# A change to a kernel

A Trainium2 kernel in Tile for eight cores. Each change is traced through the code before it is run; then its result is given, and at the end why.

## The inputs

From the reference program:

~~~python
kernel_name = 'mk_conv_preact_d1_conv_nchw256_54c41c'
~~~

The reference program's inputs, by name, type and shape, before any split over the cores:

~~~text
x: bfloat16 [64, 256, 28, 28]
L0_conv_M: bfloat16 [256, 256, 3, 3]
L0_conv_Z: bfloat16 [8, 256, 256, 3, 3]
L0_conv_alpha: bfloat16 [256, 1, 1]
L0_conv_rv: bfloat16 [1, 8]
~~~

## The kernel

This version passes the check below.

~~~python
import ml_dtypes
import numpy as np
from concourse import mybir
from concourse.libnrt import PhysicalAddress, logical_to_physical_core_id
from concourse.replica_groups import get_dma_mask_from_physical
CORES = ("core_a", "core_b", "hbm")
BF = mybir.dt.bfloat16
F32 = mybir.dt.float32
F16 = mybir.dt.float16
ALU = mybir.AluOpType
ACT = mybir.ActivationFunctionType
AX = mybir.AxisListType
GROUPS = [list(range(8))]
SLOTS = 12
GROUP, LAG = 6, 3
ROUNDS = 32
CREDITS = -(-(ROUNDS - SLOTS) // GROUP)
Q = 392
NI = 8
HW = 784
T = 14
W = 28
ORDER = (0, 3, 1, 2)
def input_shard_spec():
    return {
        "x": (CORES, None, None, None),
        "L0_conv_M": (CORES, None, None, None),
        "L0_conv_Z": (None, CORES, None, None, None),
    }
def _tables():
    p = np.arange(96)[:, None]
    c = np.zeros((96, 41), np.float32)
    c[:, 0:32] = p % 32 == np.arange(32)
    c[:, 32:40] = p // 32 == np.arange(8) % 3
    c[64:96, 40] = 1.0
    p = np.arange(128)[:, None]
    g = np.where(p // 8 == np.arange(128) // 8, -1.0, 0.0)
    return c, g.astype(ml_dtypes.bfloat16)
def kernel(tc, ins, outs):
    nc = tc.nc
    x, M, Z = ins["x"], ins["L0_conv_M"], ins["L0_conv_Z"]
    alpha, rv = ins["L0_conv_alpha"], ins["L0_conv_rv"]
    out = outs[0]
    tab_d, neg_d = (nc.inline_tensor(t, name=f"table{k}") for k, t in enumerate(_tables()))
    from contextlib import ExitStack
    with ExitStack() as st:
        const = st.enter_context(tc.sbuf_pool(name="const", bufs=1))
        upool = st.enter_context(tc.sbuf_pool(name="u", bufs=3))
        rpool = st.enter_context(tc.sbuf_pool(name="r", bufs=2))
        tmp = st.enter_context(tc.sbuf_pool(name="tmp", bufs=2))
        opool = st.enter_context(tc.sbuf_pool(name="o", bufs=3))
        psum = st.enter_context(tc.psum_pool(name="ps", bufs=4))
        zt = [const.tile([96, 3, 1152], BF, name=f"zt{ic}") for ic in range(2)]
        xt = [const.tile([128, 2, HW], BF, name=f"x{i}") for i in range(NI)]
        tab = const.tile([96, 41], F32, name="tab")
        neg32 = const.tile([128, 128], F32, name="neg32")
        neg = const.tile([128, 128], BF, name="neg")
        rvb = const.tile([96, 8], BF, name="rvb")
        pk = const.tile([96, 9], F32, name="pk")
        coef = const.tile([96, 3], F32, name="coef")
        rsel = const.tile([96, 3, 32], BF, name="rsel")
        al_b = const.tile([128, 2], BF, name="al_b")
        al = const.tile([128, 2], F32, name="al")
        nal = const.tile([128, 2], F32, name="nal")
        zero = const.tile([128, 512], BF, name="zero")
        gate = const.tile([1, 2], BF, name="gate")
        sg0 = const.tile([128, 1], BF, name="sg0")
        PAIRS = ((0, 3), (1, 2))
        g1 = [const.tile([128, 32, 3], BF, name=f"g1_{ic}") for ic in range(2)]
        gsum = [const.tile([128, 32, 3], BF, name=f"gsum{ic}") for ic in range(2)]
        wmine = [[const.tile([128, 32, 6], BF, name=f"wm{ic}{k}") for k in range(2)] for ic in range(2)]
        wall = [[const.tile([128, 256, 6], BF, name=f"wall{ic}{k}") for k in range(2)] for ic in range(2)]
        slots = [const.tile([128, 7, Q], BF, name=f"slot{k}")
                 for k in range(SLOTS)]
        zf = Z.rearrange("k o i a b -> (k o) (i a b)")
        mf = M.rearrange("o i a b -> o (i a b)")
        def load_x(eng, i):
            eng.dma_start(xt[i][:], x[i].rearrange("(h p) a b -> p h (a b)", p=128))
        st.enter_context(tc.manual_schedule())
        nc.vector.memset(zero[:], 0.0)
        nc.scalar.dma_start(tab[:], tab_d[:])
        for ic in range(2):
            cols = slice(ic * 1152, ic * 1152 + 1152)
            nc.sync.dma_start(zt[ic][:, 0:2, :], zf[0:192, cols].rearrange("(g p) f -> p g f", p=96))
            if ic == 0:
                nc.sync.dma_start(rvb[:], rv[0:1, :].to_broadcast([96, 8]))
            nc.sync.dma_start(zt[ic][0:64, 2, :], zf[192:256, cols])
            nc.sync.dma_start(zt[ic][64:96, 2, :], mf[:, cols])
        nc.sync.dma_start(neg[:], neg_d[:])
        for ic in range(2):
            nc.sync.dma_start(xt[0][:, ic, :], x[0, 128 * ic:128 * ic + 128].rearrange("p a b -> p (a b)"))
        load_x(nc.sync, 1)
        with nc.allow_non_contiguous_dma(reason="two values per partition"):
            nc.sync.dma_start(al_b[:], alpha.rearrange("(h p) a b -> p (h a b)", p=128))
        cc = st.enter_context(tc.collective(
            replica_groups=GROUPS, shared_outs=[w[:] for half in wall for w in half] + [s[:] for s in slots],
            sems=4 + SLOTS + CREDITS))
        nc.scalar.activation(sg0[:], zero[:, 0:1], ACT.Sign)
        warm = psum.tile([128, 512], F32, name="warm", tag="A")
        def keep_warm(n):
            for _ in range(n):
                nc.tensor.matmul(warm[:], zero[:, 0:128], zero[:], start=True, stop=True)
        keep_warm(8)
        nc.vector.tensor_copy(pk[:, 8:9], tab[:, 40:41])
        nc.vector.tensor_tensor(pk[:, 0:8], rvb[:], tab[:, 32:40], op=ALU.mult)
        nc.vector.tensor_reduce(coef[:], pk[:].rearrange("p (g b) -> p g b", b=3), axis=AX.X, op=ALU.add)
        nc.vector.tensor_tensor(rsel[:], tab[:, 0:32].unsqueeze(1).to_broadcast([96, 3, 32]),
                                coef[:].unsqueeze(2).to_broadcast([96, 3, 32]), op=ALU.mult)
        nc.gpsimd.tensor_copy(neg32[:], neg[:])
        def weight_banks():
            return {ky: psum.tile([128, 512], F32, name=f"wps{ky}", tag="B") for ky in (0, 2, 1)}
        def weight_sums(ic, wps, groups):
            for g in groups:
                for ky in (0, 2, 1):
                    for kx in range(3):
                        nc.tensor.matmul(
                            wps[ky][:, kx * 32:kx * 32 + 32],
                            zt[ic][:, g, 3 * ky + kx::9],
                            rsel[:, g, :],
                            start=(g == 0 and kx == 0), stop=(g == 2 and kx == 2), skip_group_check=True,
                        )
        def weight_signs(ic, wps):
            for ky, dst in ((0, wmine[ic][0][:, :, 0:3]), (2, wmine[ic][0][:, :, 3:6]), (1, g1[ic][:])):
                nc.scalar.activation(
                    dst.rearrange("p j k -> p k j"),
                    wps[ky][:, 0:96].rearrange("p (k j) -> p k j", j=32), ACT.Sign)
        def weight_transform(ic):
            (m0, m1) = (w[:] for w in wmine[ic])
            nc.vector.tensor_tensor(gsum[ic][:], m0[:, :, 0:3], m0[:, :, 3:6], op=ALU.add)
            nc.vector.tensor_tensor(gsum[ic][:], gsum[ic][:], g1[ic][:], op=ALU.add)
            nc.vector.tensor_scalar(m1[:, :, 0:3], gsum[ic][:], 0.5, None, op0=ALU.mult)
            nc.vector.tensor_tensor(m1[:, :, 3:6], m1[:, :, 0:3], g1[ic][:], op=ALU.subtract)
        def gather(ic, k):
            sem = cc.sems[2 * ic + k]
            inc = cc.remote_dma_broadcast_einops(
                wall[ic][k][:].rearrange("p (r j) c -> p r (j c)", r=8),
                wmine[ic][k][:].rearrange("p j c -> p (j c)"),
                remote_sem=sem, repeat="R p f -> S p R f")
            cc.wait_inc(sem, inc, acquire=[wall[ic][k][:]])
        def sums_on_pe(i, ic):
            mps = psum.tile([128, 112], F32, name="mps", tag="A")
            for c in range(7):
                nc.tensor.matmul(mps[:], neg[:], xt[i][:, ic, c * 112:c * 112 + 112],
                                 start=(c == 0), stop=(c == 6))
            return mps
        def reduced(nsum, ic, mps):
            nc.vector.tensor_reduce(nsum[:, ic:ic + 1], mps[:], axis=AX.X, op=ALU.add)
        def sums_on_act(i, ic, part):
            junk = rpool.tile([128, HW], BF, name="junk", tag="junk")
            nc.scalar.activation(junk[:], xt[i][:, ic, :], ACT.Copy, accum_out=part[:, ic:ic + 1])
        def signs(i, r, nsum, ic, rows=slice(0, 28)):
            px = slice(W * rows.start, W * rows.stop)
            nc.scalar.activation(r[:, ic, px], xt[i][:, ic, px], ACT.Sign,
                                 bias=nsum[:, ic:ic + 1], scale=float(8 * HW))
        def new_r():
            return rpool.tile([128, 2, HW], BF, name="r")
        def new_u():
            return upool.tile([128, 2, 4, T, W], BF, name="u")
        def transform(r, u, pos, c=slice(0, 2), t0=0, t1=T):
            rr = r[:].rearrange("p c (t e w) -> p c t e w", t=T, e=2)
            ev, od = rr[:, c, :, 0, :], rr[:, c, :, 1, :]
            if pos == 0:
                a = max(t0, 1)
                nc.vector.tensor_tensor(u[:, c, 0, a:t1], od[:, :, a - 1:t1 - 1], od[:, :, a:t1], op=ALU.subtract)
                if t0 == 0:
                    nc.vector.tensor_scalar(u[:, c, 0, 0], od[:, :, 0], -1.0, None, op0=ALU.mult)
            elif pos == 3:
                b = min(t1, T - 1)
                nc.vector.tensor_tensor(u[:, c, 3, t0:b], ev[:, :, t0 + 1:b + 1], ev[:, :, t0:b], op=ALU.subtract)
                if t1 == T:
                    nc.vector.tensor_scalar(u[:, c, 3, T - 1], ev[:, :, T - 1], -1.0, None, op0=ALU.mult)
            else:
                nc.vector.tensor_tensor(u[:, c, pos, t0:t1], od[:, :, t0:t1], ev[:, :, t0:t1],
                                        op=ALU.add if pos == 1 else ALU.subtract)
        spans = {1: (slice(0, W), slice(0, W)), 0: (slice(1, W), slice(0, W - 1)),
                 2: (slice(0, W - 1), slice(1, W))}
        def banks(own=False):
            p1, p0 = psum.tile([128, 2, 256], F32, name="p1", tag="A"), psum.tile([128, 2, 256], F32, name="p0", tag="B")
            if not own:
                return p0, p1, p1, p0
            p2, p3 = psum.tile([128, 2, 256], F32, name="p2", tag="A"), psum.tile([128, 2, 256], F32, name="p3", tag="B")
            return p0, p1, p2, p3
        def matmuls(step, u, acc, pos, ic, start, stop):
            i, oh, t0, m = step
            pair, k = next((p, p.index(pos)) for p in PAIRS if pos in p)
            out_rows = acc[pos][:, k, 0:m * W].rearrange("p (t w) -> p t w", t=m)
            for n, kx in enumerate((1, 0, 2)):
                so, si = spans[kx]
                nc.tensor.matmul(
                    out_rows[:, :, so],
                    wall[ic][pair == (1, 2)][:, 128 * oh:128 * oh + 128, 3 * k + kx],
                    u[:, ic, pos, t0:t0 + m, si],
                    start=start and n == 0, stop=stop and n == 2, skip_group_check=True,
                )
        def conv(step, u, acc, part=None):
            for pos in (1, 2, 0, 3):
                if part is not None and pos == 3:
                    nc.tensor.matmul(acc[0][:, 0, 200:200 + part.shape[1]], neg32[:], part[:], start=True, stop=True)
                for ic in range(2):
                    matmuls(step, u, acc, pos, ic, ic == 0, ic == 1)
        def output(step, acc, order, batch=()):
            i, oh, t0, m = step
            pa, pb = acc[1], acc[0]
            f = m * W
            ot = opool.tile([128, Q], BF, name="ot")
            x_px = xt[i][:, oh, 2 * W * t0:2 * W * t0 + 2 * f]
            x_rows = x_px.rearrange("p (t e w) -> p e t w", t=m, e=2)
            ot_rows = ot[:, 0:2 * f].rearrange("p (t e w) -> p e t w", t=m, e=2)
            t2 = tmp.tile([128, 7, 2, W], F32, name="t2")
            def add(o, pos, scale, rest):
                p = acc[pos][:, pos in (2, 3), 0:f].rearrange("p (t w) -> p t w", t=m)
                nc.vector.scalar_tensor_tensor(o, p, scale[:, oh:oh + 1], rest, op0=ALU.mult, op1=ALU.add)
            if order is not None:
                terms = [(pos, k, nal if (pos, k) == (2, 1) else al) for pos in order
                         for k in {0: (0,), 3: (1,)}.get(pos, (0, 1))]
                rest = [x_rows[:, 0], x_rows[:, 1]]
                left = [3, 3]
                for pos, k, scale in terms:
                    left[k] -= 1
                    o = t2[:, 0:m, k] if left[k] else ot_rows[:, k]
                    add(o, pos, scale, rest[k])
                    rest[k] = o
                return ot
            c12 = tmp.tile([128, 2, 196], F16, name="c12")
            nc.scalar.copy(c12[:, :, 0:f], pa[:, :, 0:f])
            if batch:
                nsum = const.tile([128, 2 * len(batch)], F32, name=f"nsum{batch[0]}")
                nc.scalar.copy(nsum[:], pb[:, 0, 200:200 + 2 * len(batch)])
                for k, j in enumerate(batch):
                    nsums[j] = nsum[:, 2 * k:2 * k + 2]
            sd = tmp.tile([128, 2, 196], F16, name="sd")
            nc.vector.tensor_tensor(sd[:, 0, 0:f], c12[:, 0, 0:f], c12[:, 1, 0:f], op=ALU.add)
            nc.vector.tensor_tensor(sd[:, 1, 0:f], c12[:, 0, 0:f], c12[:, 1, 0:f], op=ALU.subtract)
            sd_rows = sd[:, :, 0:f].rearrange("p e (t w) -> p e t w", t=m)
            pb_rows = pb[:, :, 0:f].rearrange("p e (t w) -> p e t w", t=m)
            nc.vector.tensor_tensor(t2[:, 0:m].rearrange("p t e w -> p e t w"), pb_rows, sd_rows, op=ALU.add)
            nc.vector.scalar_tensor_tensor(
                ot[:, 0:2 * f], t2[:, 0:m].rearrange("p t e w -> p (t e w)"), al[:, oh:oh + 1],
                x_px, op0=ALU.mult, op1=ALU.add)
            return ot
        o5 = out.rearrange("(r i) (h p) a b -> i h p r (a b)", r=8, p=128)
        credits, rounds = [], []
        def deliver(step, ot):
            i, oh, t0, m = step
            n = len(rounds)
            rounds.append(None)
            slot = slots[n % SLOTS]
            f = 2 * W * m
            px = slice(2 * W * t0, 2 * W * t0 + f)
            g, first = divmod(n - SLOTS, GROUP)
            if g >= 0 and first == 0:
                cc.wait_inc(cc.sems[4 + SLOTS + g], credits[g], block_collective=True)
            for arm in tc.SwitchCoreId([mybir.EngineType.Pool, mybir.EngineType.SP], n=256):
                rank = arm.logical % 8
                root = arm.logical - rank
                def phys(r):
                    return logical_to_physical_core_id(root + r, arm.node_id_4, trn_type="TRN2")
                mask = [get_dma_mask_from_physical(phys(r), phys(0)) for r in range(8)]
                if rank:
                    dpa = PhysicalAddress.from_phys(phys(0), node_id=arm.node_id_4)
                    cc.remote_dma(slot[:, rank - 1, 0:f], ot[:, 0:f], remote_sem=cc.sems[4 + n % SLOTS],
                                  pid=dpa.pnc, routing_id=dpa.rid, dma_engine_mask=mask[rank])
                    if 0 < n < 4:
                        nc.sync.dma_start(gate[:], ot[0:1, 0:2])
                        load_x(nc.sync, 4 + n)
                else:
                    if n == 0:
                        for k in range(5, NI):
                            load_x(nc.sync, k)
                    nc.sync.dma_start(o5[i, oh, :, 0, px], ot[:, 0:f])
                    cc.wait_inc(cc.sems[4 + n % SLOTS], sum(bin(m).count("1") for m in mask[1:]), acquire=[slot[:]])
                    nc.sync.dma_start(o5[i, oh, :, 1:8, px], slot[:, :, 0:f])
            g, left = divmod(n - LAG - GROUP + 1, GROUP)
            if left == 0 and 0 <= g < CREDITS:
                free = [slots[k % SLOTS][:] for k in range(GROUP * g, GROUP * g + GROUP)]
                credit = cc.remote_sem_update_broadcast(cc.sems[4 + SLOTS + g], release=free)
                credits.append(credit.ins.remote_sem_inc())
        steps = [(i, oh, t0, 7) for i in range(NI) for t0 in (0, 7) for oh in range(2)]
        acc, rs, us, parts, nsums = {}, {}, {}, {}, {}
        def start(s):
            acc[s] = banks(i_of(s) == NI - 1)
            conv(steps[s], us[steps[s][0]], acc[s], parts.get(s))
        i_of = lambda s: steps[s][0]
        def finish(s):
            deliver(steps[s], output(steps[s], acc[s], (0, 3, 1, 2) if s < 2 else (1, 2, 0, 3) if i_of(s) == NI - 1 else None,
                                    next((b for b in total_at if total_at[b] == s), ())))
        before, behind = {}, {}
        total_at = {}
        def at(table, s, *what):
            table.setdefault(s, []).append(what)
        batches = {(2,): (3, 1), (3,): (6, 3), (4, 5): (10, 6), (6, 7): (18, 14)}
        batch_of = {}
        for batch, (total, first) in batches.items():
            total_at[batch] = total
            for k, j in enumerate(batch):
                batch_of[j] = batch
                for ic in range(2):
                    at(before, first + 2 * k + ic, "sum", j, ic)
                    at(behind, max(4 * j - 8, total) + ic, "sign", j, ic)
                for k4, pos in enumerate((1, 2, 0, 3)):
                    at(behind, 4 + (k4 + 1) // 2 if j == 2 else 4 * j - 5 + k4, "u", j, pos)
        sums = {}
        def prepare(what, j, k):
            if what == "sum":
                batch = batch_of[j]
                if (j, k) == (batch[0], 0):
                    sums[batch] = tmp.tile([128, 2 * len(batch)], F32, name="part")
                    parts[total_at[batch]] = sums[batch]
                sums_on_act(j, k, sums[batch][:, 2 * batch.index(j):])
            elif what == "sign":
                if k == 0:
                    rs[j] = new_r()
                signs(j, rs[j], nsums[j], k)
            else:
                if j not in us:
                    us[j] = new_u()
                transform(rs[j], us[j], k)
        rs[0], us[0], rs[1], us[1] = new_r(), new_u(), new_r(), new_u()
        n0, n1 = (const.tile([128, 2], F32, name=f"n{i}") for i in range(2))
        wps = weight_banks()
        weight_sums(0, wps, range(3))
        weight_signs(0, wps)
        gather(0, 0)
        weight_transform(0)
        gather(0, 1)
        wps = weight_banks()
        weight_sums(1, wps, range(2))
        m0 = []
        for ic in range(2):
            keep_warm(1)
            m0.append(sums_on_pe(0, ic))
        weight_sums(1, wps, (2,))
        for ic in range(2):
            reduced(n0, ic, m0[ic])
            signs(0, rs[0], n0, ic, slice(0, 16))
        weight_signs(1, wps)
        gather(1, 0)
        for ic in range(2):
            for pos in ORDER:
                transform(rs[0], us[0], pos, slice(ic, ic + 1), 0, 7)
            if ic == 0:
                weight_transform(1)
                gather(1, 1)
        m1 = [sums_on_pe(1, ic) for ic in range(2)]
        for ic in range(2):
            signs(0, rs[0], n0, ic, slice(16, 28))
        nc.sync.dma_start(gate[:], wmine[1][1][0:1, 0, 4:6])
        for i in (2, 3, 4):
            load_x(nc.sync, i)
        acc[0], acc[1] = banks(), banks()
        for ic in range(2):
            for pair in PAIRS:
                for s in range(2):
                    for pos in pair:
                        matmuls(steps[s], us[0], acc[s], pos, ic, ic == 0 and pos == pair[0], ic == 1 and pos == pair[1])
        for ic in range(2):
            reduced(n1, ic, m1[ic])
            signs(1, rs[1], n1, ic)
        for s in range(len(steps)):
            for one in before.get(s, ()):
                prepare(*one)
            if s == 0:
                for pos in ORDER:
                    transform(rs[0], us[0], pos, t0=7)
                nc.vector.tensor_copy(al[:], al_b[:])
                nc.vector.tensor_scalar(nal[:], al_b[:], -1.0, None, op0=ALU.mult)
            if 1 < s + 1 < len(steps):
                start(s + 1)
            finish(s)
            if s in (0, 1):
                for pos in (1, 2) if s == 0 else (0, 3):
                    transform(rs[1], us[1], pos)
            for one in behind.get(s, ()):
                prepare(*one)
~~~

## The check

Each version is built for the chip and then run in the instruction-level simulator with its race detector on. The run must end, and the outputs must be finite and agree with the reference within bounds. A version can fail by a data race, a semaphore race, a deadlock, NaN or inf, wrong values, a read of memory that it has not written, or a refusal by the build. The simulator fills memory that was never written with NaN and refuses most reads of bytes that still belong to an earlier tile. Tile gives a tile its slot at its first write; tiles of one tag take their slots in the order in which the code first writes them, while other ready work may be reordered; a deadlock over slots is found when the kernel is built. The race detector takes semaphore waits and drains, with what follows from them, as order. Queue order serves between TensorE's matmuls and transposes, except in the row-tile case below; on another engine it does not order a compute instruction's write after an earlier compute instruction's read, whatever the distance. It also counts as data races, when nothing orders them, two engines on one PSUM bank and 32-partition quadrant, reads included; two matmuls from different row tiles of one tiling mode into one bank and quadrant; and two Pool instructions in which different Q7 cores both read or both write the same 16 partitions, the cores being counted from each operand's start partition. A wait on an engine's compute instruction covers its earlier compute instructions. Most reads of SBUF or PSUM bytes last written under another tensor's name are refused, padding included.

## Change 1, to the kernel above

~~~diff
--- before.py
+++ after.py
@@ -282,23 +282,23 @@
             conv(steps[s], us[steps[s][0]], acc[s], parts.get(s))
         i_of = lambda s: steps[s][0]
         def finish(s):
-            deliver(steps[s], output(steps[s], acc[s], (0, 3, 1, 2) if s < 2 else (1, 2, 0, 3) if i_of(s) == NI - 1 else None,
+            deliver(steps[s], output(steps[s], acc[s], (0, 3, 1, 2) if s == 0 else (1, 2, 0, 3) if i_of(s) == NI - 1 else None,
                                     next((b for b in total_at if total_at[b] == s), ())))
         before, behind = {}, {}
         total_at = {}
         def at(table, s, *what):
             table.setdefault(s, []).append(what)
-        batches = {(2,): (3, 1), (3,): (6, 3), (4, 5): (10, 6), (6, 7): (18, 14)}
+        batches = {(2, 3): (4, (1, 2, 3, 4)), (4, 5, 6, 7): (10, (5, 6, 7, 7, 8, 8, 9, 9))}
         batch_of = {}
-        for batch, (total, first) in batches.items():
+        for batch, (total, when) in batches.items():
             total_at[batch] = total
             for k, j in enumerate(batch):
                 batch_of[j] = batch
                 for ic in range(2):
-                    at(before, first + 2 * k + ic, "sum", j, ic)
-                    at(behind, max(4 * j - 8, total) + ic, "sign", j, ic)
+                    at(before, when[2 * k + ic], "sum", j, ic)
+                    at(behind, (total if k == 0 else max(4 * j - 8, total + 2)) + ic, "sign", j, ic)
                 for k4, pos in enumerate((1, 2, 0, 3)):
-                    at(behind, 4 + (k4 + 1) // 2 if j == 2 else 4 * j - 5 + k4, "u", j, pos)
+                    at(behind, 5 + k4 // 2 if j == 2 else max(4 * j - 5 + k4, total + 2 + k4 // 2), "u", j, pos)
         sums = {}
         def prepare(what, j, k):
             if what == "sum":
~~~

### Trace

1. Hunks in order.
 - `finish`: the ordered DVE path is now used for `s == 0` instead of `s < 2`. Step 1 therefore goes through `c12`, `sd` and `t2` with the two banks of `acc[1]`.
 - `batches`: (2,),(3,) at totals 3 and 6 become (2,3) at total 4. (4,5),(6,7) at totals 10 and 18 become (4,5,6,7) at total 10. An explicit `when` list gives the loop trips of the sums. Touched: tag `part` (widths 4 and 8), the `nsum` tiles, `p0` columns from 200, and `parts[4]`, `parts[10]`.
 - "sign" and "u" trips get new formulas. Touched: `r` (bufs 2) and `u` (bufs 3).

2. Does step 1 on the `None` path compute the same sum? `acc[1] = banks()` is p0,p1,p1,p0, so pos 1 and 2 are the halves of p1, and pos 0 and 3 the halves of p0. `sd` holds c1+c2 and c1−c2, `pb_rows` adds p0 and p3, and `al` scales last. The ordered terms give al·(p0+p1+p2) and al·(p3+p1−p2), which agree. `al` is written in trip 0. `total_at` has no value 1, so `batch` is empty there. This hunk closes.

3. Widths: `acc[0][:, 0, 200:200 + part.shape[1]]` ends at 204 or 208, below 256, and data uses 196 columns. `nsum` is `2 * len(batch)`, so 4 or 8, and `nsums[j]` slices at 2k. These match the producer's `sums[batch][:, 2 * batch.index(j):]`.

4. When is each `part` column written, and when is it read? The reader is the fp32 matmul in `conv`, reached from `start(s)` with `parts.get(s)`. The loop runs `before[s]` first, then `start(s + 1)`, then `finish(s)`. Hence `start(total)` runs in trip total−1, and all sums must sit in trips ≤ total−1.
 - Batch (4,5,6,7): last sum in trip 9, `start(10)` in trip 9 after `before[9]`. All eight columns are written first.
 - Batch (2,3): `when` = (1,2,3,4). Trip 1 allocates `part` [128,4], sets `parts[4]` and writes column 0. Trip 2 writes column 1 and trip 3 writes column 2. Then `start(s + 1)` in trip 3 is `start(4)`, whose `parts.get(4)` is this tile. Column 3 (sample 3, ic 1) is written by `before[4]` in trip 4.

5. Could the later write still come ahead of the matmul? The matmul `neg32[:], part[:]` is traced before the ACT `accum_out` that fills column 3, so the dependency recorded between them is write-after-read: the ACT waits for the matmul. No line orders the reverse, and nothing else writes column 3. `part[:]` names all four columns, so PE reads 128 fp32 values never written. This is the first tile of tag `part`, and the pools live to the end, so no earlier tile wrote those bytes.

6. Consequence: with NaN fill, `p0` column 203 becomes NaN. `nsum2` carries it into `nsums[3]` column 1, and that is the bias of sample 3's ic 1 `Sign`. The damage starts at the read in `start(4)`, before any output uses it.

7. Remaining trips. Sample 2 signs at 4,5 and u at 5,5,6,6; within trip 5 the sign is appended first. `start(8)` is in trip 7. Sample 3 signs at 6,7, u at 7–10, `start(12)` in trip 11. Sample 4 signs at 10,11, u at 12,12,13,14, needed in 15. Sample 5 signs at 12,13, u at 15–18, needed in 19. Samples 6 and 7 sign at 16,17 and 20,21, with u ending at 22 and 26, needed in 23 and 27. All are in time.

8. Slots: `r4` at trip 10 takes the slot of `r2`, last read in trip 6; `r5` at 12 takes that of `r3`, last read in 10. `u3` at 7 takes `u0`'s slot, last used by step 3; `u4` at 12 takes `u1`'s, last used by step 7. No wait closes on itself, and the delayed ACT write of column 3 waits only on a matmul whose inputs precede it.

9. Semaphores, credits and `deliver` are unchanged, so no new increment or wait arises.

10. Weighing: the only fault found is the read of `part` column 3 in `start(4)`, one trip before its writer. It happens on every core and on every schedule. The expected failure is a read of never-written memory; if the read itself is tolerated, the same place would surface as NaN.

Verdict before the run: it reads memory that it has not written, or goes out of bounds (chance of passing: 3 in 100).

### Result

The version read memory that it had not written, or went out of bounds.

~~~text
concourse.bass_interp.WorkerFailure: Worker process crashed during simulation: 1 (exit code 1), 2 (exit code 1), 3 (exit code 1), 4 (exit code 1), 5 (exit code 1), 6 (exit code 1), 7 (exit code 1), 8 (exit code 1)
Worker 1 raised RuntimeError: Attempt to read data for sbuf tensor part_825 (id: 61) accessed memory that's partially uninitialized
(The other workers' errors are in this exception's `raised`, and on stderr.)
~~~

## Trying a fix

Steps 4 and 5 of the trace found this: `part_825` in the message is very likely the [128, 4] tile of batch (2, 3), "partially uninitialized" in column 3 at `start(4)`. The fourth sum must be traced by trip 3, in `before[3]`.

~~~diff
--- before.py
+++ after.py
@@ -289,5 +289,5 @@
         def at(table, s, *what):
             table.setdefault(s, []).append(what)
-        batches = {(2, 3): (4, (1, 2, 3, 4)), (4, 5, 6, 7): (10, (5, 6, 7, 7, 8, 8, 9, 9))}
+        batches = {(2, 3): (4, (1, 2, 3, 3)), (4, 5, 6, 7): (10, (5, 6, 7, 7, 8, 8, 9, 9))}
         batch_of = {}
         for batch, (total, when) in batches.items():
~~~

`before[3]` now writes columns 2 and 3 ahead of `start(4)`, and the batch at total 10 already finishes in `before[9]`. Tile sizes, slots, PSUM banks and semaphores stay the same; two `junk` tiles in one trip fit two buffers and are only written. Sample 3 is loaded before the loop. The remaining risk is a fault in the merged batches, or in step 1's new output path, that the early stop hid. Chance of passing: 91 in 100.

The patched version passed the check.

The pass confirms that `(1, 2, 3, 3)` cures the read of column 3 and that no second fault lay behind it in the simulator; the patched version was not run on a chip. The four-wide batch stays; given up is only the spread of its sums over four trips. "must be traced by trip 3, in `before[3]`" is too narrow: `before[3]` is the latest table entry that serves, and `before[2]` would meet the deadline too. The second list needs no mending.

## Why change 1 failed

The rule that decides the case, that a read of memory never written is refused, comes from the check. In the first kernel the lines were protected by arithmetic: `first + 2 * k + ic` gave last trips 2, 4, 9 and 17 for totals 3, 6, 10 and 18, each below its total.

A chip would be harmed (not run): the matmul would multiply whatever bytes lie there, and `nsums[3]` would bias the `Sign` of sample 3's second half with a wrong sum.

The trace in hindsight. Step 4 decided it, by running the loop at trip 3, and step 5 showed that no dependency could reverse the order. Recounting the trips and slots in steps 7 and 8 agrees with the code. The result settles that the read itself is refused, so the NaN of step 6 is never reached. The patched version keeps the new `finish` condition and the new sign and "u" trips, and its pass supports steps 2, 7 and 8 in the simulator, though no run tested those hunks alone.

To carry over. When work is rescheduled through a hand-written list of trips, compare each producer's trip with the trip in which the consumer is issued: here `start(s + 1)` makes the deadline one less than the stated total.
